# A change to a kernel

A Trainium2 kernel in raw Bass for eight cores. Each change is traced through the code before it is run; then its result is given, and at the end why.

## The inputs

From the reference program:

~~~python
kernel_name = 'mk_macaron_d1_jaxref_4096_70c49c'
~~~

The reference program's inputs, by name, type and shape, before any split over the cores:

~~~text
L0_attn_x: float32 [2, 4096, 4096]
L0_attn_Wq: float32 [4096, 4096]
L0_attn_Wk: float32 [128, 4096]
L0_attn_Wv: float32 [128, 4096]
L0_attn_Wo: float32 [4096, 4096]
L0_ffn_W_base: float32 [4096, 4096]
L0_ffn_b_base: float32 [4096]
L0_ffn_W_router: float32 [8, 4096]
L0_ffn_A: float32 [8, 16, 4096]
L0_ffn_B: float32 [8, 4096, 16]
~~~

## The kernel

This version passes the check below. Parts that the changes do not touch are left out, as marked.

~~~python
import numpy as np
import concourse.bass as bass
import concourse.mybir as mybir
from concourse.bass_utils import run_bass_kernel_spmd
from contextlib import ExitStack
F32 = mybir.dt.float32
BF16 = mybir.dt.bfloat16
AX = mybir.AxisListType
ALU = mybir.AluOpType
ACT = mybir.ActivationFunctionType
D = 4096
NC = 32
H = 32
DH = 128
OWN = 1024
EXT = 1536
NKC = EXT // 128
SCALE = 1.0 / float(np.sqrt(128.0))
EPS = 1e-5
AW = 56784
PE, ACE, DVE, POOL, SP = "tensor", "scalar", "vector", "gpsimd", "sync"
ENGS = (SP, POOL, ACE, DVE, PE)
class Prog:
    def __init__(self):
        self.ops = {e: [] for e in ENGS}
        self.cnt = {e: 0 for e in ENGS}
    def emit(self, e, fn, waits=(), inc=True):
        self.ops[e].append((fn, tuple(t for t in waits if t is not None), e if inc else None, 1))
        if inc:
            self.cnt[e] += 1
        return (e, self.cnt[e])
    def dma(self, e, sem, out, in_, waits=()):
        self.cnt.setdefault(sem, 0)
        self.cnt[sem] += 16
        self.ops[e].append((lambda q, o=out, i=in_: q.dma_start(out=o, in_=i),
                            tuple(t for t in waits if t is not None), sem, 16))
        return (sem, self.cnt[sem])
    def drain(self, e=DVE):
        self.ops[e].append((lambda v: v.drain(), (), None, 0))
    def now(self, e):
        return (e, self.cnt[e]) if self.cnt[e] else None
def resh(ap, shape):
    names = [chr(97 + i) for i in range(len(shape))]
    return ap.rearrange("p (" + " ".join(names) + ") -> p " + " ".join(names),
                        **{n: s for n, s in zip(names, shape)})
class Region:
    def __init__(self, t, off, words):
        self.t, self.off, self.end = t, off, off + words
    def f32(self, words, shape=None):
        o = self.off
        self.off += words
        assert self.off <= self.end, (self.off, self.end)
        ap = self.t[:, o:o + words]
        return resh(ap, shape) if shape else ap
    def bf16(self, n, shape=None):
        ap = self.f32((n + 1) // 2).bitcast(BF16)
        return resh(ap, shape) if shape else ap
    def sub(self, words):
        o = self.off
        self.off += words
        assert self.off <= self.end, (self.off, self.end)
        return Region(self.t, o, words)
    def again(self):
        return Region(self.t, self.off, self.end - self.off)
def build():
    nc = bass.Bass("TRN2", target_bir_lowering=False, dynamic_dma_scratch_size=2048)
    dt = lambda n, s, d=F32, k="ExternalInput": nc.dram_tensor(n, s, d, kind=k).ap()
    xp_h = dt("xp", [12, 128, NC * 128])
    xr_h = dt("xr", [3, NC, 128, 512])
    wb_h = dt("wb", [NC, 128, D])
# ... lines 71 to 75 left out
    wr_h = dt("wr", [128, NC * 8])
    bs_h = dt("bs", [128, D])
    bb_h = dt("bb", [128, NC])
    cos_h = dt("cosx", [3, 128, 512])
    sin_h = dt("sinx", [3, 128, 512])
    a01_h = dt("a01", [128, 16])
    vm_h = dt("vm", [128, NKC])
    eye_h = dt("eye", [128, 128])
    out_h = dt("out", [2, NC, 128, 512], F32, "ExternalOutput")
    x1h = dt("x1h", [3, NC, 128, 512], F32, "Internal")
    x2h = dt("x2h", [2, NC, 128, 512], F32, "Internal")
    ctx = ExitStack()
    E = ctx.enter_context
    arena = E(nc.sbuf_tensor("arena", [128, AW], F32))
    PS = E(nc.psum_tensor("PS", [128, 4096], F32))
    bank = lambda b: PS[:, b * 512:(b + 1) * 512]
    bankh = lambda b: PS[:, b * 512:(b + 1) * 512].bitcast(BF16)
    pr = Prog()
    root = Region(arena, 0, AW)
    cst = root.sub(1488)
    XCR = [root.sub(8192) for _ in range(3)]
    OR = root.sub(16384)
    WR = [root.sub(2048) for _ in range(3)]
    SGR = root.sub(4096)
    KVR = root.sub(4096)
    xc = [r.again().bf16(NC * 512, (NC, 512)) for r in XCR]
    wring = [r.bf16(NC * 128, (NC, 128)) for r in WR]
    stg_r = SGR.again()
    stg = [stg_r.f32(2048) for _ in range(2)]
    idb = cst.bf16(128)
    onesb = cst.bf16(128)
    onesf = cst.f32(128)
    one1 = cst.f32(1)
    eps1 = cst.f32(1)
    eps4 = cst.f32(1)
    bh = cst.f32(NC)
    vmf = cst.f32(NKC)
    vmb = cst.bf16(NKC)
    a01 = cst.f32(16)
    eyef = cst.f32(128)
    rst = cst.f32(NC * 8)
    ltm = cst.f32(32, (4, 8))
    eq1 = cst.f32(32, (4, 8))
    eq2 = cst.f32(32, (4, 8))
    msk = cst.f32(32, (4, 8))
    m1 = cst.f32(4)
    m2 = cst.f32(4)
    dm = cst.f32(4)
    p1 = cst.f32(4)
    p2 = cst.f32(4)
    rcol = cst.f32(4)
    hwt = cst.bf16(512)
    msb = [cst.f32(128) for _ in range(2)]
    o1 = OR.again()
    ring_r = o1.sub(4736)
    ring = [ring_r.again().f32(4608)[:, k * 512:(k + 1) * 512] for k in range(9)]
    f_ar = ring_r.bf16(NC * 136, (NC, 136))
    f_sq = ring_r.bf16(NC * 128, (NC, 128))
    f_hs = ring_r.f32(512)
    f1 = dict(ar=f_ar,
              acc1=o1.f32(1536), acc2=o1.f32(1536))
    bbr = o1.sub(2048)
    f1["bb"] = bbr.again().bf16(D)
    csr = [bbr.f32(512) for _ in range(4)]
    hwr = o1.sub(768)
    f1["hw"] = hwr.bf16(EXT)
    rhr = o1.sub(1536)
    f1["rh"] = rhr.again().f32(1536)
    tabh = [rhr.f32(512) for _ in range(2)]
    xsr = o1.sub(2048)
    f1["xs"] = [xsr.f32(512) for _ in range(4)]
    tmr = o1.sub(1024)
    f1["tmp"] = [tmr.f32(512) for _ in range(2)]
    sqr = o1.sub(1024)
    f1["sqs"] = [sqr.again().f32(1024)[:, k * 512:(k + 1) * 512] for k in range(2)]
    vTb = [sqr.bf16(512) for _ in range(2)]
    OT = OR.again().bf16(2 * H * 512, (2, H, 512))
    ring2 = [OR.again().f32(8192)[:, k * 512:(k + 1) * 512] for k in range(16)]
    x1r = XCR[1].again()
    f2 = dict(ar=x1r.bf16(NC * 136, (NC, 136)), bb=x1r.bf16(D),
              xs=[x1r.f32(512) for _ in range(4)], tmp=[x1r.f32(512) for _ in range(2)],
              hw=x1r.bf16(OWN))
    kv2 = KVR.again()
    f2.update(acc1=kv2.f32(1024), acc2=kv2.f32(1024), sqs=[kv2.f32(512) for _ in range(2)],
              rh=kv2.f32(1024))
    kvr = KVR.again()
    krb = kvr.bf16(EXT)
    vext = kvr.bf16(NKC * 130, (NKC, 130))
    tab = [[kvr.f32(512) for _ in range(2)] for _ in range(2)]
    att = XCR[2].again()
    sgb = [att.bf16(3072) for _ in range(2)]
    rt1 = [att.f32(512) for _ in range(2)]
    rt2 = [att.f32(512) for _ in range(2)]
    qrb = [att.bf16(512) for _ in range(2)]
    utm = [att.f32(128) for _ in range(4)]
    obf = [att.bf16(128) for _ in range(8)]
    usm = [att.f32(8) for _ in range(2)]
    x2v = XCR[2].again().f32(8192)
    xbuf = [KVR.again().f32(4096), x2v[:, 0:4096], x2v[:, 4096:8192], SGR.again().f32(4096)]
    pr.dma(SP, "cst", eyef, eye_h)
    pr.dma(SP, "cst", bh, bb_h)
    pr.dma(SP, "cst", vmf, vm_h)
    pr.dma(SP, "cst", a01, a01_h)
    c_cst = pr.dma(SP, "cst", rst, wr_h)
    pr.emit(DVE, lambda v: v.memset(onesb, 1.0 / D))
    pr.emit(DVE, lambda v: v.memset(onesf, 1.0 / D))
    pr.emit(DVE, lambda v: v.memset(one1, 1.0))
    pr.emit(DVE, lambda v: v.memset(eps1, EPS))
    c_set = pr.emit(DVE, lambda v: v.memset(eps4, 4.0 * EPS))
    pr.emit(DVE, lambda v: v.tensor_copy(idb, eyef), [c_cst])
    pr.emit(DVE, lambda v: v.tensor_copy(vmb, vmf))
    pr.drain()
    c_con = pr.emit(DVE, lambda v: v.tensor_scalar(bh, bh, 0.5, None, ALU.mult))
    stg_free = [None, None]
    stg_n = [0]
    def stage(src, dst, extra=None, parts=1):
        k = stg_n[0] % 2
        stg_n[0] += 1
        g = pr.dma(SP, "stg%d" % k, stg[k], src, [stg_free[k]])
        s3 = resh(stg[k], (16, 128))
        c = None
        for j in range(parts):
            n = 16 // parts
            c = pr.emit(ACE, lambda a, d=dst[:, j * n:(j + 1) * n, :], s=s3[:, j * n:(j + 1) * n, :]:
                        a.activation(d, s, ACT.Copy), [g, extra] if j == 0 else [])
        stg_free[k] = c
        return c
    wt_n = [0]
    wt_done = {}
    def wtile(src, parts=1, half=None, k=None):
        if half in (None, 0):
            k = wt_n[0]
            wt_n[0] += 1
            wt_done[k] = {"tok": [None, None]}
        w = wring[k % 3]
        free = wt_done[k - 3].get("end") if k >= 3 else None
        if k >= 3:
            assert free is not None, k
        for hf in ((0, 1) if half is None else (half,)):
            wt_done[k]["tok"][hf] = stage(src[:, hf * 2048:(hf + 1) * 2048],
                                          w[:, hf * 16:(hf + 1) * 16, :],
                                          free if hf == 0 else None, parts)
        return k
    g_n = [0]
    bank_free = {}
    def kpart(wk, rhs_t, rdy=(), stop=False, chunks=range(NC), g=None, per=None):
        w = wring[wk % 3]
        tk = wt_done[wk]["tok"]
        if g is None:
            g = g_n[0]
            g_n[0] += 1
        b = g % 4
        tok = None
        for n, c in enumerate(chunks):
            ws = []
            if n == 0:
                ws = [tk[0], bank_free.get(b)] + list(rdy)
            if c == 16:
                ws = ws + [tk[1]]
            fin = (n == len(chunks) - 1)
            tok = pr.emit(PE, lambda t, c=c, b=b, w=w, n=n, fin=fin, r=rhs_t: t.matmul(
                bank(b), w[:, c, :], r[:, c, :], start=(n == 0), stop=(fin and stop)), ws, fin)
            if per is not None:
                per(n)
        return g, tok
    ar_free = [None, None]
    def aphase_piece(f, xct, p, rdy, lo=None):
        b = 4 + p // 2
        o = (p % 2) * 256
        tok = None
        for c in range(NC):
            ws = list(rdy) + [ar_free[p // 2]] if c == 0 else []
            tok = pr.emit(PE, lambda t, c=c, b=b, o=o, p=p: t.matmul(
                bank(b)[:, o:o + 136], xct[:, c, p * 128:(p + 1) * 128], f["ar"][:, c, :],
                start=(c == 0), stop=(c == NC - 1)), ws, c == NC - 1)
        return tok
    gt = {"d": None, "a": None, "pe": None}
    def gating(f, t, a_tok, r_tok, b6_free):
        arv = resh(PS[:, 4 * 512:6 * 512], (4, 256))
        rh = f["rh"][:, t * 512:(t + 1) * 512]
        tok = None
        for p in range(4):
            tok = pr.emit(PE, lambda q, p=p: q.matmul(
                bank(6)[:, p:p + 1], rh[0:1, p * 128:(p + 1) * 128], one1[0:1, 0:1],
                start=True, stop=True), [r_tok, b6_free, c_set] if p == 0 else [], p == 3)
        rc = pr.emit(ACE, lambda a: a.activation(rcol, bank(6)[:, 0:4], ACT.Copy), [tok, gt["d"]])
        pr.emit(DVE, lambda v: v.tensor_copy(ltm, arv[:, :, 128:136]), [a_tok])
        pr.drain()
        pr.emit(DVE, lambda v: v.reduce_max(m1, ltm, axis=AX.X))
        pr.drain()
        b8 = lambda x: x.unsqueeze(2).broadcast_to([128, 4, 8])
        pr.emit(DVE, lambda v: v.tensor_tensor(eq1, ltm, b8(m1), ALU.is_equal))
        pr.drain()
        pr.emit(DVE, lambda v: v.scalar_tensor_tensor(msk, eq1, -1e30, ltm, ALU.mult, ALU.add))
        pr.drain()
        pr.emit(DVE, lambda v: v.reduce_max(m2, msk, axis=AX.X))
        pr.drain()
        pr.emit(DVE, lambda v: v.tensor_tensor(eq2, msk, b8(m2), ALU.is_equal))
        pr.emit(DVE, lambda v: v.tensor_tensor(dm, m1, m2, ALU.subtract))
        pr.drain()
        d = pr.emit(DVE, lambda v: v.tensor_tensor(dm, dm, rcol, ALU.mult), [rc])
        pr.emit(ACE, lambda a: a.activation(p1, dm, ACT.Sigmoid, scale=2.0), [d])
        s = pr.emit(ACE, lambda a: a.activation(p2, dm, ACT.Sigmoid, scale=-2.0))
        pr.emit(DVE, lambda v: v.scalar_tensor_tensor(eq1, eq1, 2.0, b8(p1), ALU.mult, ALU.mult), [s])
        pr.emit(DVE, lambda v: v.scalar_tensor_tensor(eq2, eq2, 2.0, b8(p2), ALU.mult, ALU.mult))
        pr.drain()
        pr.emit(DVE, lambda v: v.tensor_tensor(eq1, eq1, eq2, ALU.add))
        pr.drain()
        h4 = resh(hwt, (4, 8, 16))
        tok = None
        for p in range(4):
            tok = pr.emit(DVE, lambda v, p=p: v.tensor_tensor(
                h4[:, p], resh(arv[:, p, 0:128], (8, 16)),
                eq1[:, p, :].unsqueeze(2).broadcast_to([128, 8, 16]), ALU.mult), [gt["pe"]] if p == 0 else [])
        gt["d"] = tok
        tp = None
        for p in range(4):
            tp = pr.emit(PE, lambda q, p=p: q.transpose(
                bankh(4)[:, p * 128:(p + 1) * 128], hwt[:, p * 128:(p + 1) * 128], idb),
                [tok] if p == 0 else [], p == 3)
        gt["pe"] = tp
        hw = pr.emit(ACE, lambda a: a.activation(
            f["hw"][:, t * 512:(t + 1) * 512], bankh(4)[:, 0:512], ACT.Copy), [tp])
        ar_free[0], ar_free[1] = hw, tok
        return hw
    def bpart(f, of, t, g, hw_tok):
        return pr.emit(PE, lambda q, b=g % 4: q.matmul(
            bank(b), f["bb"][:, of * 128:(of + 1) * 128], f["hw"][:, t * 512:(t + 1) * 512],
            start=False, stop=True), [hw_tok])
    ev_n = [0]
    xs_ld = {}
    xs_free = [[] for _ in range(4)]
    st_tok = {}
    def load_xs(f, n, src, extra=()):
        k = n % 4
        xs_ld[n] = pr.dma(SP, "xs%d" % k, f["xs"][k], src, list(xs_free[k]) + list(extra))
    acc_tok = {}
    tmp_free = [None, None]
    sqs_free = [None, None]
    def evac(f, kind, of, t, g, mm, dst, stat=True):
        n = ev_n[0]
        ev_n[0] += 1
# ... lines 318 to 320 left out
        b = g % 4
        if kind == "ffn":
            tm = f["tmp"][j]
            e = pr.emit(DVE, lambda v: v.tensor_tensor(
                tm, bank(b), f["rh"][:, t * 512:(t + 1) * 512], ALU.mult), [mm, xs_ld[n]])
            pr.drain()
            ev = pr.emit(DVE, lambda v: v.scalar_tensor_tensor(
                xs, tm, bh[:, of:of + 1], xs, ALU.add, ALU.add))
        else:
            e = ev = pr.emit(DVE, lambda v: v.tensor_tensor(xs, bank(b), xs, ALU.add), [mm, xs_ld[n]])
        bank_free[b] = e
        st = pr.dma(POOL, "st%d" % k, dst, xs, [ev])
        st_tok[(kind, of, t)] = st
        free = [st]
        if stat:
            a1 = f["acc1"][:, t * 512:(t + 1) * 512]
            a2 = f["acc2"][:, t * 512:(t + 1) * 512]
            s = f["sqs"][j]
            sq = pr.emit(ACE, lambda a: a.activation(s, xs, ACT.Square), [ev, sqs_free[j]])
            p = pr.emit(POOL, lambda q: q.tensor_tensor(a1, a1, xs, ALU.add), [ev, acc_tok.get((f is f2, t))])
            q2 = pr.emit(POOL, lambda q: q.tensor_tensor(a2, a2, s, ALU.add), [sq])
            acc_tok[(f is f2, t)] = q2
            sqs_free[j] = q2
            acc_tok[t] = q2
            free += [p, sq]
        xs_free[k] = free
        return ev
    xp_ld = {}
    xb_free = [None] * 4
    A0 = {}
    def xslot(i):
        return i % 3 if i < 8 else (0, 3)[i % 2]
    def load_piece(i):
        k = xslot(i)
        ex = [xb_free[k]]
        if k == 3:
            ex += [stg_free[0], stg_free[1]]
        xp_ld[i] = pr.dma(SP, "xp%d" % k, xbuf[k], xp_h[i], ex)
    hs_free = [None]
    msb_free = [None, None]
    b6_free = [None]
    b7_free = [None]
    sq_free = [None]
    mean_tok = {}
    ctr_tok = {}
    var_tok = {}
    ap_tok = {}
    def piece_mean(i):
        x = xbuf[xslot(i)]
        pr.emit(POOL, lambda q: q.tensor_tensor(f_hs, x[:, 0:512], x[:, 512:1024], ALU.add),
                [xp_ld[i], hs_free[0]])
        tok = pr.now(POOL)
        for k in range(2, 8):
            tok = pr.emit(POOL, lambda q, k=k: q.tensor_tensor(
                f_hs, f_hs, x[:, k * 512:(k + 1) * 512], ALU.add), [tok])
        mm = None
        for k in range(4):
            mm = pr.emit(PE, lambda t, k=k: t.matmul(
                bank(6)[:, 0:128], onesf, f_hs[:, k * 128:(k + 1) * 128], start=(k == 0), stop=(k == 3)),
                [tok, b6_free[0], c_set] if k == 0 else [], k == 3)
        hs_free[0] = mm
        j = i % 2
        mean_tok[i] = b6_free[0] = pr.emit(ACE, lambda a: a.activation(
            msb[j], bank(6)[:, 0:128], ACT.Copy), [mm, msb_free[j]])
    def piece_center(i):
        t, p = i // 4, i % 4
        k = xslot(i)
        x = resh(xbuf[k], (NC, 128))
        o = xc[t][:, :, p * 128:(p + 1) * 128]
        ws = [mean_tok[i], xp_ld[i]]
        if i == 8:
            ws += [xb_free[1], xb_free[2]]
        ctr_tok[i] = xb_free[k] = msb_free[i % 2] = pr.emit(DVE, lambda v, j=i % 2: v.tensor_tensor(
            o, x, msb[j].unsqueeze(1).broadcast_to([128, NC, 128]), ALU.subtract), ws)
        if k == 3:
            stg_free[0] = stg_free[1] = ctr_tok[i]
    def piece_var(i):
        t, p = i // 4, i % 4
        o = xc[t][:, :, p * 128:(p + 1) * 128]
        sq = pr.emit(ACE, lambda a: a.activation(f_sq, o, ACT.Square), [ctr_tok[i], sq_free[0]])
        mm = None
        for c in range(NC):
            mm = pr.emit(PE, lambda q, c=c, p=p: q.matmul(
                bank(7)[:, p * 128:(p + 1) * 128], onesb, f_sq[:, c, :],
                start=(c == 0), stop=(c == NC - 1)),
                [sq, b7_free[0]] if c == 0 else [], c == NC - 1)
        sq_free[0] = mm
        var_tok[i] = mm
    def rchain(f, t, src, tok):
        rh = f["rh"][:, t * 512:(t + 1) * 512]
        s = pr.emit(ACE, lambda a: a.activation(rh, src, ACT.Sqrt, bias=eps4, scale=4.0), [tok, c_set])
        r = pr.emit(DVE, lambda v: v.reciprocal(rh, rh), [s])
        return s, r
    load_piece(0)
    pr.emit(ACE, lambda a: a.activation(f1["ar"][:, :, 128:136], resh(rst, (NC, 8)), ACT.Copy), [c_cst])
    stage(wa_h[:, 0:2048], f1["ar"][:, 0:16, 0:128])
    ar_tok = stage(wa_h[:, 2048:4096], f1["ar"][:, 16:32, 0:128])
    load_piece(1)
    load_piece(2)
    W = {}
    W[0] = wtile(wb_h[0])
    memz = pr.emit(DVE, lambda v: v.memset(f1["acc1"], 0.0))
    memz = pr.emit(DVE, lambda v: v.memset(f1["acc2"], 0.0))
    pr.ops[POOL].append((lambda q: q.drain(), (memz,), None, 0))
    def piece_work(i):
        piece_center(i)
        ap_tok[i] = aphase_piece(f1, xc[i // 4], i % 4, [ctr_tok[i], ar_tok])
        piece_var(i)
    LD_AFTER = {4: 7, 5: 9, 6: 8, 8: 10, 9: 11}
    bb_tok = [None]
    piece_mean(0)
    for i in range(4):
        if i + 1 < 8:
            piece_mean(i + 1) if i + 1 in xp_ld else None
        piece_work(i)
        if i == 0:
            load_piece(3)
            W[1] = wtile(wb_h[1])
        if i == 1:
            load_piece(4)
            W[2] = wtile(wb_h[2])
        if i == 2:
            load_piece(5)
            stage(bs_h[:, 0:2048], resh(f1["bb"], (NC, 128))[:, 0:16, :])
            bb_tok[0] = stage(bs_h[:, 2048:4096], resh(f1["bb"], (NC, 128))[:, 16:32, :])
        if i == 3:
            load_piece(6)
    hw_tok = {}
    def tile_gate(t):
        s, r = rchain(f1, t, bank(7), var_tok[4 * t + 3])
        b7_free[0] = s
        hw_tok[t] = gating(f1, t, ap_tok[4 * t + 3], r, b6_free[0])
        b6_free[0] = pr.now(ACE)
    order = [(of, t) for t in range(3) for of in range(3)]
    order += [(of, t) for of in range(3, 29) for t in range(3)]
    order += [(of, t) for t in (2, 0, 1) for of in range(29, 32)]
    pos = {ot: n for n, ot in enumerate(order)}
    def f1_load(n):
        if n < len(order):
            of, t = order[n]
            load_xs(f1, n, xr_h[t, of])
    for n in range(4):
        f1_load(n)
    pend = []
    def f1_k(of, t, rdy=()):
        g, tok = kpart(W[of], xc[t], rdy)
        pend.append((of, t, g))
        return tok
    def f1_b():
        of, t, g = pend.pop(0)
        mm = bpart(f1, of, t, g, hw_tok[t] if of < 3 else None)
        evac(f1, "ffn", of, t, g, mm, x1h[t, of])
        f1_load(pos[(of, t)] + 4)
        return mm
    for t in range(3):
        nxt = list(range(4 * t + 4, 4 * t + 8)) if t < 2 else []
        rdy = [ctr_tok[4 * t + 3], bb_tok[0]]
        for of in range(3):
            if of == 0:
                tile_gate(t)
            wt_done[W[of]]["end"] = f1_k(of, t, rdy)
            if nxt and of < 3:
                i = nxt.pop(0)
                if i not in mean_tok:
                    piece_mean(i)
                if i + 1 < 12 and i + 1 in xp_ld and i + 1 not in mean_tok:
                    piece_mean(i + 1)
                piece_work(i)
                if i in LD_AFTER:
                    load_piece(LD_AFTER[i])
        while pend:
            f1_b()
        while nxt:
            i = nxt.pop(0)
            if i not in mean_tok:
                piece_mean(i)
            if i + 1 < 12 and i + 1 in xp_ld and i + 1 not in mean_tok:
                piece_mean(i + 1)
            piece_work(i)
            if i in LD_AFTER:
                load_piece(LD_AFTER[i])
    W[3] = wtile(wb_h[3])
    for of in range(3, 29):
        if of + 1 < 32:
            W[of + 1] = wtile(wb_h[of + 1])
        for t in range(3):
            tok = f1_k(of, t)
            f1_b()
        wt_done[W[of]]["end"] = tok
    W[30] = wtile(wb_h[30])
    W[31] = wtile(wb_h[31])
    rg_ld = {}
    rg_free = {}
    def ring_load(rg, n, src, extra):
        k = n % len(rg)
        rg_ld[n] = pr.dma(SP, "rg%d" % k, rg[k], src, [rg_free.get(k)] + list(extra))
    def bstats(f, t, extra=()):
        a1 = f["acc1"][:, t * 512:(t + 1) * 512]
        a2 = f["acc2"][:, t * 512:(t + 1) * 512]
        k1 = pr.emit(PE, lambda q: q.matmul(bank(6), onesf, a1, start=True, stop=True),
                     [acc_tok[t], b6_free[0]])
        k2 = pr.emit(PE, lambda q: q.matmul(bank(7), onesf, a2, start=True, stop=True), [b7_free[0]])
        m = b6_free[0] = pr.emit(ACE, lambda a: a.activation(a1, bank(6), ACT.Copy), [k1])
        q = pr.emit(ACE, lambda a: a.activation(a2, a1, ACT.Square), [k2, m])
        v = b7_free[0] = pr.emit(DVE, lambda v: v.tensor_tensor(a2, bank(7), a2, ALU.subtract), [q])
        return m, v
    def bcenter(f, t, c, n, rg, dst, mean_tok_, pe_tok):
        k = n % len(rg)
        o = dst[:, c, :]
        rg_free[k] = pr.emit(DVE, lambda v: v.tensor_tensor(
            o, rg[k], f["acc1"][:, t * 512:(t + 1) * 512], ALU.subtract),
            [rg_ld[n], mean_tok_, pe_tok])
        return rg_free[k]
    x1_tiles = (2, 0, 1)
    x1_seq = [(t, c) for t in x1_tiles for c in range(NC)]
    x1_n = [0]
    ar_last = hw_tok[2]
    def x1_load(k):
        for _ in range(k):
            n = x1_n[0]
            if n >= len(x1_seq):
                return
            t, c = x1_seq[n]
            ring_load(ring, n, x1h[t, c], [st_tok[("ffn", c, t)], ar_last, ctr_tok[11], sq_free[0]])
            x1_n[0] += 1
    bm = {}
    bv = {}
    ctr2 = {}
    xdone = {}
    def x1_center(a, b):
        for n in range(a, b):
            t, c = x1_seq[n]
            ctr2[(t, c)] = bcenter(f1, t, c, n, ring, xc[t], bm[t], xdone[t])
            x1_load(1)
    for t in (2,):
        for of in range(29, 32):
            tok = f1_k(of, t)
            f1_b()
        xdone[t] = tok
    x1_load(9)
    for of in range(29, 32):
        tok = f1_k(of, 0)
        f1_b()
        if of == 29:
            bm[2], bv[2] = bstats(f1, 2)
        lo = (of - 29) * 11
        x1_center(lo, min(32, lo + 11))
    xdone[0] = tok
    Wk = Wv = None
    for of in range(29, 32):
        tok = f1_k(of, 1)
        f1_b()
        wt_done[W[of]]["end"] = tok
        if of == 29:
            bm[0], bv[0] = bstats(f1, 0)
            Wk = wtile(wk_h)
        if of == 30:
            Wv = wtile(wv_h)
        if of == 31:
            WQ = {0: wtile(wq_h[0])}
# ... lines 581 to 587 left out
    r2_tok = {}
    evac_end = pr.now(DVE)
    def tables(t, j):
        a2 = f1["acc2"][:, t * 512:(t + 1) * 512]
        cs = csr[2 * j:2 * j + 2]
        pr.dma(SP, "cs%d" % j, cs[0], cos_h[t], [f1_end, cs_free[j]])
# ... lines 594 to 602 left out
    st_all = [st_tok[("ffn", 31, t)] for t in range(3)] + [st_tok[("ffn", 30, 1)], st_tok[("ffn", 29, 1)]]
    def rope(src, tb, dst, t1, t2, eng, ws, wadd=()):
        pr.emit(DVE, lambda v: v.tensor_tensor(t1, src, tb[0], ALU.mult), ws)
        pr.emit(DVE, lambda v: v.tensor_tensor(t2[0:64], src[64:128], tb[1][0:64], ALU.mult))
        e = pr.emit(DVE, lambda v: v.tensor_tensor(t2[64:128], src[0:64], tb[1][64:128], ALU.mult))
        if eng == DVE:
            pr.drain()
        return e, pr.emit(eng, lambda v: v.tensor_tensor(dst, t1, t2, ALU.add), [e] + list(wadd))
# ... lines 611 to 617 left out
        tok = None
# ... lines 619 to 628 left out
    def k_evac(t, tb):
        b = kv_bank[t][0]
        e, k = rope(bank(b), tb, krb[:, t * 512:(t + 1) * 512], f1["tmp"][0], f1["tmp"][1], DVE,
                    [kv_pe[(t, 0)], xb_free[0]])
        kv_free[b] = e
        kv_ev[(t, 0)] = k
    vtp = {}
    b7v = [None]
    def v_evac(t):
        b = kv_bank[t][1]
        j = t % 2
        kv_free[b] = pr.emit(DVE, lambda v: v.tensor_tensor(
            vTb[j], bank(b), f1["acc2"][:, t * 512:(t + 1) * 512], ALU.mult),
            [kv_pe[(t, 1)], acc_tok[1], vtp.get(j)])
# ... lines 643 to 673 left out
    NU = 2 * H
# ... lines 675 to 685 left out
    kv_done = []
    def q_mm(u, per=None):
        h, hf = u // 2, u % 2
        w = wring[WQ[h] % 3]
        tk = wt_done[WQ[h]]["tok"]
        b = u % 2
        tok = None
# ... lines 693 to 705 left out
    def q_rope(u):
        j = u % 2
        e, k = rope(bank(j), tab[u % 2], qrb[j], rt1[j], rt2[j], POOL,
                    [q_pe[u], q_rb.get(u - 2), tab_tok[u % 2]] + kv_done, [sc_ev.get((u - 2, 5))])
        q_ev[u] = e
        q_rb[u] = k
    def ext_slot(e):
        return 8 + e if e < 2 else (e - 2 if e < 10 else e)
    SB = [(2,), (3,), (4,), (5,), (0, 1), (6, 7)]
    def s_col(j, p):
        if 2 <= j <= 5:
            return (j - 2) * 512 + p * 128
        if j < 2:
            return 2048 + j * 256 + p * 128
        return 2560 + (j - 6) * 256 + (p - 2) * 128
    def score(u, k):
        hf = u % 2
# ... lines 723 to 725 left out
        tok = None
# ... lines 727 to 739 left out
        hf = u % 2
        b = 5 + p % 2
        base = 2 * (p // 2)
        tok = None
# ... lines 744 to 756 left out
    def combine(u, p):
        hf = u % 2
        b = 5 + p % 2
        U = bank(b)
# ... lines 761 to 764 left out
        Q = hf * 4 + p
# ... lines 766 to 780 left out
    def trans(u):
        h, hf = u // 2, u % 2
        tp = None
        for p in range(4):
            tp = pr.emit(PE, lambda q, p=p: q.transpose(
                bankh(7)[:, p * 128:(p + 1) * 128], obf[(u % 2) * 4 + p], idb),
                [cmb[(u, 3)], o_ev.get(u - 1), b7v[0]] if p == 0 else [], p == 3)
        tp_pe[u] = tp
        o_ev[u] = pr.emit(ACE, lambda a: a.activation(OT[:, hf, h, :], bankh(7)[:, 0:512], ACT.Copy),
                          [tp] + o_ws)
    o_ws = []
    def slot(u, filler):
        if u < NU:
            q_rope(u)
        def per(c):
            if u >= 1 and u - 1 < NU:
                if c == 0:
# ... lines 798 to 813 left out
    SC_AT = [13, 15, 18, 23, 26, 29]
# ... lines 815 to 829 left out
    WT = {}
    wo_g = {}
    def wo_k(of, t, rdy=(), per=None, chunks=range(NC), g=None):
        return kpart(WT[of], OT[:, t], rdy, stop=True, chunks=chunks, g=g, per=per)
    for u in range(NU):
        h, hf = u // 2, u % 2
# ... lines 836 to 846 left out
    g_n[0] = 0
    def fill_a(per):
        rd = [o_ev[NU - 4], q_ev[NU - 2]]
        wo_g[(0, 0)] = kpart(WT[0], OT[:, 0], rd, stop=False, chunks=range(0, 31), g=0, per=per)
    slot(u, fill_a)
    def fill_b(per):
        rd = [o_ev[NU - 3], q_ev[NU - 1]]
        wo_g[(0, 1)] = kpart(WT[0], OT[:, 1], rd, stop=False, chunks=range(0, 31), g=1, per=per)
    slot(NU, fill_b)
    att_pe = av_end[NU - 1]
    def last_h(t, g, tok):
        return pr.emit(PE, lambda q: q.matmul(bank(g), wring[WT[0] % 3][:, 31, :], OT[:, t, 31, :],
                                              start=False, stop=True), [tok])
# ... lines 860 to 876 left out
    def wo_load(n):
        if n < len(worder):
            of, t = worder[n]
            load_xs(f2, n, x1h[t, of])
# ... lines 881 to 888 left out
    def wo_group(of, t):
        g, mm = wo_k(of, t, [sb_free[2], sb_free[3]] if g_n[0] < 4 else [])
        evac(f2, "wo", of, t, g, mm, x2h[t, of])
        wo_load(wpos[(of, t)] + 4)
        return mm
    wstart = True
    for of in range(1, 29):
        if of + 2 < 32:
            pass
        tok = None
# ... lines 899 to 925 left out
    for of in range(29, 32):
        tok = wo_group(of, 0)
    o0_done = tok
    b6_free[0] = kv_free[5]
    b7_free[0] = o_ev[NU - 1]
    b6_free[0] = cmb[(NU - 1, 3)]
# ... lines 932 to 938 left out
    def x2_load(k):
        for _ in range(k):
            n = x2_n[0]
            if n >= len(x2_seq):
                return
            t, c = x2_seq[n]
            ring_load(ring2, n, x2h[t, c], [st_tok[("wo", c, t)], o0_done])
            x2_n[0] += 1
    def x2_center(a, b):
        for n in range(a, b):
            t, c = x2_seq[n]
            ctr3[(t, c)] = bcenter(f2, t, c, n, ring2, xc3[t], bm2[t], tp_pe[NU - 1])
            x2_load(1)
# ... lines 952 to 954 left out
    WF = {}
    for of in range(29, 32):
        tok = wo_group(of, 1)
# ... lines 958 to 963 left out
    ar_free[0] = kv_free[4]
    ar_free[1] = cmb[(NU - 1, 2)]
    rchain_tok = {}
    hw2 = {}
    def rchain2(t):
        a2 = f2["acc2"][:, t * 512:(t + 1) * 512]
        s, r = rchain(f2, t, a2, bv2[t])
        rchain_tok[t] = r
# ... lines 972 to 975 left out
    def f2_load(n):
        if n < len(forder):
            of, t = forder[n]
            load_xs(f2, base_n + n, x2h[t, of], [st_tok[("wo", of, t)]])
    for n in range(4):
        f2_load(n)
    pend2 = []
    def f2_k(of, t, chase=False):
        g, tok = None, None
        if chase:
            w = wring[WF[of] % 3]
            tk = wt_done[WF[of]]["tok"]
            g = g_n[0]
            g_n[0] += 1
            b = g % 4
            for c in range(NC):
                ws = [ctr3[(t, c)]]
                if c == 0:
                    ws += [tk[0], bank_free.get(b)]
                if c == 16:
                    ws += [tk[1]]
                tok = pr.emit(PE, lambda q, c=c, b=b: q.matmul(
                    bank(b), w[:, c, :], xc3[t][:, c, :], start=(c == 0), stop=False), ws, c == NC - 1)
        else:
            g, tok = kpart(WF[of], xc3[t])
        pend2.append((of, t, g))
        return tok
    def f2_b():
        of, t, g = pend2.pop(0)
        mm = bpart(f2, of, t, g, hw2[t] if of < 3 else None)
        evac(f2, "ffn", of, t, g, mm, out_h[t, of], stat=False)
        f2_load(fpos[(of, t)] + 4)
        return mm
    f2_k(0, 0, True)
    bm2[1], bv2[1] = bstats(f2, 1)
    rchain2(0)
    x2_center(32, 42)
    f2_k(1, 0)
    for p in range(4):
        at = aphase_piece(f2, xc3[0], p, [ar2_tok])
    hw2[0] = None
    x2_center(42, 50)
    f2_k(2, 0)
    hw2[0] = gating(f2, 0, at, rchain_tok[0], b6_free[0])
    b6_free[0] = pr.now(ACE)
    rchain2(1)
    x2_center(50, 64)
    wt_done[WF[0]]["end"] = f2_k(0, 1, True)
    WF[3] = wtile(wb_h[3])
    for _ in range(3):
        f2_b()
    wt_done[WF[1]]["end"] = f2_k(1, 1)
    WF[4] = wtile(wb_h[4])
    for p in range(4):
        at = aphase_piece(f2, xc3[1], p, [])
    wt_done[WF[2]]["end"] = f2_k(2, 1)
    hw2[1] = gating(f2, 1, at, rchain_tok[1], b6_free[0])
    first3 = f2_k(3, 0)
    pend2.insert(0, pend2.pop())
    f2_b()
    for _ in range(3):
        f2_b()
    for of in range(3, 32):
        for t in range(2):
            if (of, t) == (3, 0):
                continue
            tok = f2_k(of, t)
            f2_b()
        wt_done[WF[of]]["end"] = tok
        if of + 2 < 32:
            WF[of + 2] = wtile(wb_h[of + 2])
    sems = {s: E(nc.semaphore("s_" + s)) for s in pr.cnt}
    finals = [("st%d" % k, pr.cnt["st%d" % k]) for k in range(4)]
    with nc.Block() as block:
        def mk(e):
            def run(eng):
                seen = {}
                for fn, waits, sem, by in pr.ops[e]:
                    for (we, wv) in waits:
                        if we == e and e in (PE, DVE):
                            continue
                        if wv > 0 and seen.get(we, -1) < wv:
                            eng.wait_ge(sems[we], wv)
                            seen[we] = wv
                    ins = fn(eng)
                    if sem is not None:
                        ins.then_inc(sems[sem], by)
                if e == POOL:
                    for s, v in finals:
                        eng.wait_ge(sems[s], v)
            return run
        block.sync(mk(SP))
        block.gpsimd(mk(POOL))
        block.scalar(mk(ACE))
        block.vector(mk(DVE))
        block.tensor(mk(PE))
    return nc, ctx
def _rope_tables(pos):
    inv = 1.0 / (10000.0 ** (np.arange(0, DH, 2, dtype=np.float32) / np.float32(DH)))
    f = np.outer(pos.astype(np.float32), inv)
    cos = np.zeros((len(pos), DH), dtype=np.float32)
    sin = np.zeros((len(pos), DH), dtype=np.float32)
    cos[:, 0::2] = np.cos(f); cos[:, 1::2] = np.cos(f)
    sin[:, 0::2] = np.sin(f); sin[:, 1::2] = np.sin(f)
    return cos, sin
def _tiles(w):
    o, i = w.shape
    return np.ascontiguousarray(
        w.reshape(o // 128, 128, i // 128, 128).transpose(0, 3, 2, 1)).reshape(o // 128, 128, i)
def kernel(L0_attn_x, L0_attn_Wq, L0_attn_Wk, L0_attn_Wv, L0_attn_Wo,
           L0_ffn_W_base, L0_ffn_b_base, L0_ffn_W_router, L0_ffn_A, L0_ffn_B):
    x = np.asarray(L0_attn_x, np.float32)
    B, S, _ = x.shape
# ... lines 1089 to 1099 left out
        bb=np.ascontiguousarray(f(L0_ffn_b_base).reshape(NC, 128).T),
# ... lines 1101 to 1148 left out
~~~

## The check

Each version is built for the chip and then run in the instruction-level simulator with its race detector on. The run must end, and the outputs must be finite and agree with the reference within bounds. A version can fail by a data race, a semaphore race, a deadlock, NaN or inf, wrong values, a read of memory that it has not written, or a refusal by the build. The simulator fills memory that was never written with NaN and refuses most reads of bytes that still belong to an earlier tile.

## Change 1, to the kernel above

~~~diff
--- before.py
+++ after.py
@@ -130,8 +130,8 @@
     ring_r = o1.sub(4736)
     ring = [ring_r.again().f32(4608)[:, k * 512:(k + 1) * 512] for k in range(9)]
     f_ar = ring_r.bf16(NC * 136, (NC, 136))
-    f_sq = ring_r.bf16(NC * 128, (NC, 128))
-    f_hs = ring_r.f32(512)
+    f_dg = ring_r.f32(512)
+    f_vc = ring_r.f32(4)
     f1 = dict(ar=f_ar,
               acc1=o1.f32(1536), acc2=o1.f32(1536))
     bbr = o1.sub(2048)
@@ -172,20 +172,11 @@
     usm = [att.f32(8) for _ in range(2)]
     x2v = XCR[2].again().f32(8192)
     xbuf = [KVR.again().f32(4096), x2v[:, 0:4096], x2v[:, 4096:8192], SGR.again().f32(4096)]
-    pr.dma(SP, "cst", eyef, eye_h)
-    pr.dma(SP, "cst", bh, bb_h)
-    pr.dma(SP, "cst", vmf, vm_h)
-    pr.dma(SP, "cst", a01, a01_h)
-    c_cst = pr.dma(SP, "cst", rst, wr_h)
     pr.emit(DVE, lambda v: v.memset(onesb, 1.0 / D))
     pr.emit(DVE, lambda v: v.memset(onesf, 1.0 / D))
     pr.emit(DVE, lambda v: v.memset(one1, 1.0))
     pr.emit(DVE, lambda v: v.memset(eps1, EPS))
     c_set = pr.emit(DVE, lambda v: v.memset(eps4, 4.0 * EPS))
-    pr.emit(DVE, lambda v: v.tensor_copy(idb, eyef), [c_cst])
-    pr.emit(DVE, lambda v: v.tensor_copy(vmb, vmf))
-    pr.drain()
-    c_con = pr.emit(DVE, lambda v: v.tensor_scalar(bh, bh, 0.5, None, ALU.mult))
     stg_free = [None, None]
     stg_n = [0]
     def stage(src, dst, extra=None, parts=1):
@@ -250,15 +241,16 @@
                 start=(c == 0), stop=(c == NC - 1)), ws, c == NC - 1)
         return tok
     gt = {"d": None, "a": None, "pe": None}
-    def gating(f, t, a_tok, r_tok, b6_free):
-        arv = resh(PS[:, 4 * 512:6 * 512], (4, 256))
+    def rcolumn(f, t, r_tok, b6_free):
         rh = f["rh"][:, t * 512:(t + 1) * 512]
         tok = None
         for p in range(4):
             tok = pr.emit(PE, lambda q, p=p: q.matmul(
                 bank(6)[:, p:p + 1], rh[0:1, p * 128:(p + 1) * 128], one1[0:1, 0:1],
                 start=True, stop=True), [r_tok, b6_free, c_set] if p == 0 else [], p == 3)
-        rc = pr.emit(ACE, lambda a: a.activation(rcol, bank(6)[:, 0:4], ACT.Copy), [tok, gt["d"]])
+        return pr.emit(ACE, lambda a: a.activation(rcol, bank(6)[:, 0:4], ACT.Copy), [tok, gt["d"]])
+    def gating(f, t, a_tok, rc):
+        arv = resh(PS[:, 4 * 512:6 * 512], (4, 256))
         pr.emit(DVE, lambda v: v.tensor_copy(ltm, arv[:, :, 128:136]), [a_tok])
         pr.drain()
         pr.emit(DVE, lambda v: v.reduce_max(m1, ltm, axis=AX.X))
@@ -288,6 +280,8 @@
                 h4[:, p], resh(arv[:, p, 0:128], (8, 16)),
                 eq1[:, p, :].unsqueeze(2).broadcast_to([128, 8, 16]), ALU.mult), [gt["pe"]] if p == 0 else [])
         gt["d"] = tok
+        return tok
+    def gtrans(f, t, tok):
         tp = None
         for p in range(4):
             tp = pr.emit(PE, lambda q, p=p: q.transpose(
@@ -347,110 +341,120 @@
         return ev
     xp_ld = {}
     xb_free = [None] * 4
-    A0 = {}
-    def xslot(i):
-        return i % 3 if i < 8 else (0, 3)[i % 2]
+    SLOT = (0, 1, 2, 0, 1, 2, 0, 1, 0, 3, 0, 3)
     def load_piece(i):
-        k = xslot(i)
-        ex = [xb_free[k]]
-        if k == 3:
-            ex += [stg_free[0], stg_free[1]]
-        xp_ld[i] = pr.dma(SP, "xp%d" % k, xbuf[k], xp_h[i], ex)
-    hs_free = [None]
+        k = SLOT[i]
+        for hf in range(2):
+            ex = [stg_free[hf]] if k == 3 else [xb_free[k]]
+            xp_ld[(i, hf)] = pr.dma(SP, "xp%d%s" % (k, "ab"[hf]), xbuf[k][:, hf * 2048:(hf + 1) * 2048],
+                                    xp_h[i][:, hf * 2048:(hf + 1) * 2048], ex)
     msb_free = [None, None]
     b6_free = [None]
     b7_free = [None]
-    sq_free = [None]
+    cast_tok = {}
     mean_tok = {}
     ctr_tok = {}
-    var_tok = {}
     ap_tok = {}
+    def xsl(i, hf=None):
+        t, p = i // 4, i % 4
+        cs = slice(0, NC) if hf is None else slice(hf * 16, hf * 16 + 16)
+        return xc[t][:, cs, p * 128:(p + 1) * 128]
+    def piece_cast(i):
+        k = SLOT[i]
+        for hf in range(2):
+            x = resh(xbuf[k], (NC, 128))[:, hf * 16:hf * 16 + 16, :]
+            cast_tok[(i, hf)] = pr.emit(ACE, lambda a, x=x, hf=hf: a.activation(xsl(i, hf), x, ACT.Copy),
+                                        [xp_ld[(i, hf)]] + ([xb_free[1], xb_free[2]] if i == 8 else []))
     def piece_mean(i):
-        x = xbuf[xslot(i)]
-        pr.emit(POOL, lambda q: q.tensor_tensor(f_hs, x[:, 0:512], x[:, 512:1024], ALU.add),
-                [xp_ld[i], hs_free[0]])
-        tok = pr.now(POOL)
-        for k in range(2, 8):
-            tok = pr.emit(POOL, lambda q, k=k: q.tensor_tensor(
-                f_hs, f_hs, x[:, k * 512:(k + 1) * 512], ALU.add), [tok])
         mm = None
-        for k in range(4):
-            mm = pr.emit(PE, lambda t, k=k: t.matmul(
-                bank(6)[:, 0:128], onesf, f_hs[:, k * 128:(k + 1) * 128], start=(k == 0), stop=(k == 3)),
-                [tok, b6_free[0], c_set] if k == 0 else [], k == 3)
-        hs_free[0] = mm
+        for c in range(NC):
+            ws = [cast_tok[(i, c // 16)]] if c % 16 == 0 else []
+            if c == 0:
+                ws += [b6_free[0], c_set]
+            mm = pr.emit(PE, lambda t, c=c: t.matmul(
+                bank(6)[:, 0:128], onesb, xsl(i)[:, c, :], start=(c == 0), stop=(c == NC - 1)), ws, c == NC - 1)
         j = i % 2
-        mean_tok[i] = b6_free[0] = pr.emit(ACE, lambda a: a.activation(
-            msb[j], bank(6)[:, 0:128], ACT.Copy), [mm, msb_free[j]])
-    def piece_center(i):
-        t, p = i // 4, i % 4
-        k = xslot(i)
-        x = resh(xbuf[k], (NC, 128))
-        o = xc[t][:, :, p * 128:(p + 1) * 128]
-        ws = [mean_tok[i], xp_ld[i]]
-        if i == 8:
-            ws += [xb_free[1], xb_free[2]]
-        ctr_tok[i] = xb_free[k] = msb_free[i % 2] = pr.emit(DVE, lambda v, j=i % 2: v.tensor_tensor(
-            o, x, msb[j].unsqueeze(1).broadcast_to([128, NC, 128]), ALU.subtract), ws)
+        mean_tok[i] = b6_free[0] = pr.emit(DVE, lambda v: v.tensor_copy(msb[j], bank(6)[:, 0:128]), [mm])
+        pr.drain()
+        k = SLOT[i]
+        ctr_tok[i] = xb_free[k] = pr.emit(DVE, lambda v: v.tensor_tensor(
+            xsl(i), resh(xbuf[k], (NC, 128)), msb[j].unsqueeze(1).broadcast_to([128, NC, 128]), ALU.subtract))
         if k == 3:
             stg_free[0] = stg_free[1] = ctr_tok[i]
-    def piece_var(i):
+    def piece_ag(i):
         t, p = i // 4, i % 4
-        o = xc[t][:, :, p * 128:(p + 1) * 128]
-        sq = pr.emit(ACE, lambda a: a.activation(f_sq, o, ACT.Square), [ctr_tok[i], sq_free[0]])
-        mm = None
+        b = 4 + p // 2
+        o = (p % 2) * 256
+        tok = None
         for c in range(NC):
-            mm = pr.emit(PE, lambda q, c=c, p=p: q.matmul(
-                bank(7)[:, p * 128:(p + 1) * 128], onesb, f_sq[:, c, :],
-                start=(c == 0), stop=(c == NC - 1)),
-                [sq, b7_free[0]] if c == 0 else [], c == NC - 1)
-        sq_free[0] = mm
-        var_tok[i] = mm
+            ws = [ctr_tok[i], ar_tok, ar_free[p // 2], b7_free[0]] if c == 0 else []
+            pr.emit(PE, lambda q, c=c: q.matmul(
+                bank(b)[:, o:o + 136], xsl(i)[:, c, :], f1["ar"][:, c, :],
+                start=(c == 0), stop=(c == NC - 1)), ws, False)
+            tok = pr.emit(PE, lambda q, c=c: q.matmul(
+                bank(7)[:, p * 128:(p + 1) * 128], xsl(i)[:, c, :], xsl(i)[:, c, :],
+                start=(c == 0), stop=(c == NC - 1)), [], c == NC - 1)
+        ap_tok[i] = tok
     def rchain(f, t, src, tok):
         rh = f["rh"][:, t * 512:(t + 1) * 512]
         s = pr.emit(ACE, lambda a: a.activation(rh, src, ACT.Sqrt, bias=eps4, scale=4.0), [tok, c_set])
         r = pr.emit(DVE, lambda v: v.reciprocal(rh, rh), [s])
         return s, r
+    dg_free = [None]
+    hw_tok = {}
+    gate = {}
+    def gate_a(t):
+        G = resh(bank(7), (4, 128))
+        D4 = resh(f_dg, (4, 128))
+        d = b7_free[0] = pr.emit(DVE, lambda v: v.tensor_tensor(
+            D4, G, eyef.unsqueeze(1).broadcast_to([128, 4, 128]), ALU.mult), [ap_tok[4 * t + 3], dg_free[0]])
+        gate["dg"] = d
+        pr.drain()
+        vc = pr.emit(DVE, lambda v: v.reduce_sum(f_vc, D4, axis=AX.X))
+        sq = pr.emit(ACE, lambda a: a.activation(rcol, f_vc, ACT.Sqrt, bias=eps4, scale=4.0 / D), [vc, gt["d"]])
+        rc = pr.emit(DVE, lambda v: v.reciprocal(rcol, rcol), [sq])
+        pr.drain()
+        gate["hw"] = gating(f1, t, ap_tok[4 * t + 3], rc)
+    def gate_b(t):
+        mm = pr.emit(PE, lambda q: q.matmul(bank(6), onesf, f_dg, start=True, stop=True),
+                     [gate["dg"], b6_free[0]])
+        dg_free[0] = mm
+        s, r = rchain(f1, t, bank(6), mm)
+        b6_free[0] = s
     load_piece(0)
+    pr.dma(SP, "cst", eyef, eye_h)
+    pr.dma(SP, "cst", bh, bb_h)
+    pr.dma(SP, "cst", vmf, vm_h)
+    pr.dma(SP, "cst", a01, a01_h)
+    c_cst = pr.dma(SP, "cst", rst, wr_h)
+    piece_cast(0)
+    pr.emit(DVE, lambda v: v.tensor_copy(idb, eyef), [c_cst])
+    pr.emit(DVE, lambda v: v.tensor_copy(vmb, vmf))
+    pr.emit(DVE, lambda v: v.tensor_scalar(bh, bh, 0.5, None, ALU.mult))
+    memz = pr.emit(DVE, lambda v: v.memset(f1["acc1"], 0.0))
+    memz = pr.emit(DVE, lambda v: v.memset(f1["acc2"], 0.0))
+    pr.ops[POOL].append((lambda q: q.drain(), (memz,), None, 0))
+    W = {}
+    W[0] = wtile(wb_h[0])
+    piece_mean(0)
+    load_piece(1)
+    load_piece(2)
+    piece_cast(1)
+    piece_mean(1)
+    piece_cast(2)
+    piece_mean(2)
+    load_piece(3)
+    piece_cast(3)
+    piece_mean(3)
     pr.emit(ACE, lambda a: a.activation(f1["ar"][:, :, 128:136], resh(rst, (NC, 8)), ACT.Copy), [c_cst])
     stage(wa_h[:, 0:2048], f1["ar"][:, 0:16, 0:128])
     ar_tok = stage(wa_h[:, 2048:4096], f1["ar"][:, 16:32, 0:128])
-    load_piece(1)
-    load_piece(2)
-    W = {}
-    W[0] = wtile(wb_h[0])
-    memz = pr.emit(DVE, lambda v: v.memset(f1["acc1"], 0.0))
-    memz = pr.emit(DVE, lambda v: v.memset(f1["acc2"], 0.0))
-    pr.ops[POOL].append((lambda q: q.drain(), (memz,), None, 0))
-    def piece_work(i):
-        piece_center(i)
-        ap_tok[i] = aphase_piece(f1, xc[i // 4], i % 4, [ctr_tok[i], ar_tok])
-        piece_var(i)
-    LD_AFTER = {4: 7, 5: 9, 6: 8, 8: 10, 9: 11}
-    bb_tok = [None]
-    piece_mean(0)
-    for i in range(4):
-        if i + 1 < 8:
-            piece_mean(i + 1) if i + 1 in xp_ld else None
-        piece_work(i)
-        if i == 0:
-            load_piece(3)
-            W[1] = wtile(wb_h[1])
-        if i == 1:
-            load_piece(4)
-            W[2] = wtile(wb_h[2])
-        if i == 2:
-            load_piece(5)
-            stage(bs_h[:, 0:2048], resh(f1["bb"], (NC, 128))[:, 0:16, :])
-            bb_tok[0] = stage(bs_h[:, 2048:4096], resh(f1["bb"], (NC, 128))[:, 16:32, :])
-        if i == 3:
-            load_piece(6)
-    hw_tok = {}
-    def tile_gate(t):
-        s, r = rchain(f1, t, bank(7), var_tok[4 * t + 3])
-        b7_free[0] = s
-        hw_tok[t] = gating(f1, t, ap_tok[4 * t + 3], r, b6_free[0])
-        b6_free[0] = pr.now(ACE)
+    load_piece(4)
+    piece_cast(4)
+    W[1] = wtile(wb_h[1])
+    load_piece(5)
+    piece_cast(5)
+    W[2] = wtile(wb_h[2])
     order = [(of, t) for t in range(3) for of in range(3)]
     order += [(of, t) for of in range(3, 29) for t in range(3)]
     order += [(of, t) for t in (2, 0, 1) for of in range(29, 32)]
@@ -459,11 +463,9 @@
         if n < len(order):
             of, t = order[n]
             load_xs(f1, n, xr_h[t, of])
-    for n in range(4):
-        f1_load(n)
     pend = []
-    def f1_k(of, t, rdy=()):
-        g, tok = kpart(W[of], xc[t], rdy)
+    def f1_k(of, t, rdy=(), per=None):
+        g, tok = kpart(W[of], xc[t], rdy, per=per)
         pend.append((of, t, g))
         return tok
     def f1_b():
@@ -473,38 +475,58 @@
         f1_load(pos[(of, t)] + 4)
         return mm
     for t in range(3):
-        nxt = list(range(4 * t + 4, 4 * t + 8)) if t < 2 else []
-        rdy = [ctr_tok[4 * t + 3], bb_tok[0]]
-        for of in range(3):
-            if of == 0:
-                tile_gate(t)
-            wt_done[W[of]]["end"] = f1_k(of, t, rdy)
-            if nxt and of < 3:
-                i = nxt.pop(0)
-                if i not in mean_tok:
-                    piece_mean(i)
-                if i + 1 < 12 and i + 1 in xp_ld and i + 1 not in mean_tok:
-                    piece_mean(i + 1)
-                piece_work(i)
-                if i in LD_AFTER:
-                    load_piece(LD_AFTER[i])
-        while pend:
-            f1_b()
-        while nxt:
-            i = nxt.pop(0)
-            if i not in mean_tok:
-                piece_mean(i)
-            if i + 1 < 12 and i + 1 in xp_ld and i + 1 not in mean_tok:
-                piece_mean(i + 1)
-            piece_work(i)
-            if i in LD_AFTER:
-                load_piece(LD_AFTER[i])
+        n = 4 * t + 4
+        wt_done[W[0]]["end"] = f1_k(0, t, [ctr_tok[4 * t + 3]])
+        if t > 0:
+            for _ in range(3):
+                f1_b()
+        if t == 1:
+            piece_mean(n)
+            load_piece(10)
+        piece_ag(4 * t)
+        piece_ag(4 * t + 1)
+        if t == 0:
+            piece_mean(n)
+        wt_done[W[1]]["end"] = f1_k(1, t)
+        piece_ag(4 * t + 2)
+        piece_ag(4 * t + 3)
+        if t < 2:
+            piece_mean(n + 1)
+        if t == 1:
+            load_piece(11)
+            piece_cast(10)
+            piece_cast(11)
+        gate_a(t)
+        wt_done[W[2]]["end"] = f1_k(2, t, per=lambda c, t=t: gate_b(t) if c == 8 else None)
+        if t == 0:
+            load_piece(6)
+            piece_cast(6)
+            stage(bs_h[:, 0:2048], resh(f1["bb"], (NC, 128))[:, 0:16, :])
+            bb_tok = stage(bs_h[:, 2048:4096], resh(f1["bb"], (NC, 128))[:, 16:32, :])
+            load_piece(7)
+            piece_cast(7)
+            for n in range(4):
+                f1_load(n)
+        if t < 2:
+            piece_mean(4 * t + 6)
+        gtrans_t = gtrans(f1, t, gate["hw"])
+        hw_tok[t] = (ACE, max(gtrans_t[1], bb_tok[1]))
+        if t < 2:
+            piece_mean(4 * t + 7)
+        if t == 0:
+            for i in (8, 9):
+                load_piece(i)
+                piece_cast(i)
     W[3] = wtile(wb_h[3])
+    f1_k(3, 0)
+    for _ in range(3):
+        f1_b()
     for of in range(3, 29):
         if of + 1 < 32:
             W[of + 1] = wtile(wb_h[of + 1])
         for t in range(3):
-            tok = f1_k(of, t)
+            if (of, t) != (3, 0):
+                tok = f1_k(of, t)
             f1_b()
         wt_done[W[of]]["end"] = tok
     W[30] = wtile(wb_h[30])
@@ -541,7 +563,7 @@
             if n >= len(x1_seq):
                 return
             t, c = x1_seq[n]
-            ring_load(ring, n, x1h[t, c], [st_tok[("ffn", c, t)], ar_last, ctr_tok[11], sq_free[0]])
+            ring_load(ring, n, x1h[t, c], [st_tok[("ffn", c, t)], ar_last, dg_free[0]])
             x1_n[0] += 1
     bm = {}
     bv = {}
@@ -1016,8 +1038,9 @@
     hw2[0] = None
     x2_center(42, 50)
     f2_k(2, 0)
-    hw2[0] = gating(f2, 0, at, rchain_tok[0], b6_free[0])
-    b6_free[0] = pr.now(ACE)
+    rc2 = rcolumn(f2, 0, rchain_tok[0], b6_free[0])
+    b6_free[0] = rc2
+    hw2[0] = gtrans(f2, 0, gating(f2, 0, at, rc2))
     rchain2(1)
     x2_center(50, 64)
     wt_done[WF[0]]["end"] = f2_k(0, 1, True)
@@ -1029,7 +1052,9 @@
     for p in range(4):
         at = aphase_piece(f2, xc3[1], p, [])
     wt_done[WF[2]]["end"] = f2_k(2, 1)
-    hw2[1] = gating(f2, 1, at, rchain_tok[1], b6_free[0])
+    rc2 = rcolumn(f2, 1, rchain_tok[1], b6_free[0])
+    b6_free[0] = rc2
+    hw2[1] = gtrans(f2, 1, gating(f2, 1, at, rc2))
     first3 = f2_k(3, 0)
     pend2.insert(0, pend2.pop())
     f2_b()
~~~

### Trace

1. Hunks in diff order.
   - `ring_r`: `f_sq` and `f_hs` go; `f_dg` (512 words) and `f_vc` (4) arrive.
   - The constant DMAs, `idb`, `vmb` and the `bh` halving move after `load_piece(0)`; one drain and the name `c_con` go.
   - `gating` splits into `rcolumn`, `gating` and `gtrans`.
   - Pieces load as two halves on `xp%da/b`. ScalarE casts them into `xc`, PE takes the mean in bank 6, and DVE copies `msb` and centres. `SLOT` replaces `xslot`.
   - `piece_ag` interleaves the A product (banks 4/5) with a Gram product (bank 7).
   - `gate_a` forms `f_dg`, `f_vc`, `rcol` and the gates; `gate_b` forms `rh` through bank 6.
   - The prologue and the t loop are reordered; `f1_k(3, 0)` is issued early.
   - `x1_load` waits on `dg_free[0]`. f2 calls the split gating functions.

2. Space in `ring_r`: `f_ar` takes 32*136/2 = 2176 words, and 2176 + 512 + 4 = 2692 of 4736. The later ring (4608 words) overlays all three. `ar_last` is `hw_tok[2]`, which follows the transposes, the gates and `ap_tok[11]`, so `f_ar` and `f_vc` are finished with. `dg_free[0]` is the PE read of `f_dg`. Closed.

3. Constants: `c_cst` is assigned before both of its printed users. `idb` waits on it, and the DVE ops behind wait with it, so `bh` has been loaded. `bh` is next read in `evac`, many drains later. `eyef` is read in `gate_a`, also behind the `c_cst` wait.

4. Piece flow for i = 0: the halves land in slot 0, the casts wait on `xp0a` and `xp0b`, and the mean matmuls wait on `cast_tok[(0,0)]` at c = 0 and `cast_tok[(0,1)]` at c = 16. The DVE copy of bank 6 waits on the last matmul, a drain follows, then the centre op overwrites `xc[0]`. Both casts and the PE reads precede that overwrite. `xb_free[0]` is the centre op, which also lies behind the casts, so it covers every reader of the slot.

5. Slots by hand: 3 waits for ctr 0, 4 for ctr 1, 5 for ctr 2, 6 for ctr 3, 7 for ctr 4, 8 for ctr 6 and 10 for ctr 8. Each centre is emitted before its load. `piece_cast(8)` writes `XCR[2]`, which overlays slots 1 and 2; it waits on ctr 7 and ctr 5, their last users. Piece 9 uses slot 3, the staging memory, and waits per half on `stg_free`. Piece 11 waits for ctr 9. The next `stage` call is `W[3]`, after ctr 11. No overlap and no circular wait appears.

6. Are the written bits harmed by interleaving in `piece_ag`? The two open groups are in different banks: 4 or 5, and 7. Within a bank the groups run one after another, and `first_mm` clears bits, not data, as the Trainium skill's PSUM page states. Bank 7 uses 4*128 = 512 columns, one bank. Reuse waits on `b7_free` and `ar_free`.

7. Arithmetic: the diagonal of the Gram product is each token's sum of squares. `rcol` = 1/sqrt(4*sum/D + 4eps), as before. `onesf` times `f_dg` gives the variance broadcast to all partitions, and `rchain` applies the same scaling. The values agree in form. `reduce_sum` follows a drain, `f_vc` and `rcol` cross to ScalarE and back by semaphore, and a drain follows the reciprocal of `rcol`.

8. Bank 6: the mean copy, `gate_b` and the `rchain` sqrt pass `b6_free` along. `gate_b` is issued inside the `kpart` group at c == 8, but into a different bank, so the open sum in banks 0 to 3 is untouched.

9. Group banks: t = 0 uses g 0 to 2. `f1_k(0, 1)` is g 3, then three evacuations free banks 0 to 2. `f1_k(3, 0)` is g 9 in bank 1, last held by g 5 = (2, 1), evacuated at t = 2. Pops match `order`, and `wt_done` ends exist for `W[3]` and `W[4]`. No hang here.

10. Who orders `rh` before `evac`? Formerly `tile_gate` ran `rchain` and then `gating`, whose drains stood between `v.reciprocal(rh, rh)` and the first `evac`. Now `gate_b` emits that reciprocal after all of `gating`. The emitter drops DVE's waits on itself: `if we == e and e in (PE, DVE): continue`. So only a drain, or a chain through another engine, can order it. The Trainium skill's VectorE page says that issue order does not make a same-engine read-after-write safe.
    - t = 0: after `gate_b(0)` comes `piece_mean(6)`, with its `pr.drain()`. Readers of `rh[:, 0:512]` come later. Closed.
    - t = 1: `piece_mean(10)` and its drain come next. Closed.
    - t = 2: both `if t < 2` calls are skipped, and `gtrans` emits only PE and ScalarE work. `W[3]` stages through ScalarE, and `f1_k(3, 0)` is PE. Then `f1_b()` pops (0, 2), and `evac` emits `v.tensor_tensor(tm, bank(b), f["rh"][:, 1024:1536], ALU.mult)`. In DVE's stream this is the op directly after the reciprocal writing words 1024 to 1535 of `rh`.

11. Does another wait close it? The `evac` op waits on `mm` and `xs_ld[n]`. `mm` waits for `hw_tok[2]`, which reaches back to `gate["hw"]`, a DVE count below that of the reciprocal. ScalarE's sqrt precedes the reciprocal but does not wait for it. `f1_k(3, 0)` waits on `bank_free` of an older evacuation. `xs_ld` for order position 6 depends on the evacuation at position 2. None carries the reciprocal's count. The drain inside `evac` stands after this read. Lines 318 to 320 of `evac` are left out; the printed body still needs `k`, `j` and `xs` defined, which accounts for three lines, but their text is unseen.

12. Remaining: in f2, `rchain2(0)` is followed by `gating` with drains, and `rchain2(1)` by centres and t = 0 evacuations that contain drains. Those are ordered. Left-out users of `c_con`, `sq_free` or `var_tok` cannot be judged.

13. Weighing: loads, slots, banks and formulas close. One access stays open on every schedule: at t = 2 DVE reads `rh` straight after writing it, with neither drain nor semaphore. The other changed DVE read-after-write pairs traced have a drain. The forecast is a race report on `rh`; stale values would be the second form of the same fault.

Verdict before the run: it fails with a data race (chance of passing: 17 in 100).

### Result

The version failed with a data race.

~~~text
RaceCondition: Single-core race (core 0)
READ(arena) without proper synchronization with prior op WRITE(arena) which is DVE instruction #103, but this READ is only synchronized with DVE instructions through #102.
Prior Instruction I-5224 : DVE Reciprocal out=[dt.float32@arena_set+37712:[[56784, 128], [1, 512]]] in=[dt.float32@arena_set+37712:[[56784, 128], [1, 512]]]  update:S[s_vector]++1
Current Instruction I-5227 : DVE TensorTensor out=[dt.float32@arena_set+40272:[[56784, 128], [1, 512]]] in=[dt.float32@PS_set+1024:[[4096, 128], [1, 512]], dt.float32@arena_set+37712:[[56784, 128], [1, 512]]] op=AluOpType.mult  update:S[s_vector]++1
~~~

## Trying a fix

Steps 10 and 11 found it. Offset 37712 is `rh` word 1024 (`rhr` starts at 36688), so #103 is the reciprocal of `gate_b(2)`; the multiply into 40272, `f1["tmp"][0]`, is covered only through #102. A DVE drain after that reciprocal has to separate them; in `gate_b` it serves every t.

~~~diff
--- before.py
+++ after.py
@@ -421,4 +421,5 @@
         dg_free[0] = mm
         s, r = rchain(f1, t, bank(6), mm)
+        pr.drain()
         b6_free[0] = s
     load_piece(0)
~~~

The drain stands directly behind the reciprocal in DVE's stream, ahead of every `evac` that reads `rh`, also at t = 2. It adds no semaphore count and no wait on another engine, so tokens and banks stay as they are and no deadlock can come from it. In f2, printed drains already separate the reciprocals from their DVE readers. The risk left is a second fault behind this one, in the attention part or in left-out lines that use the removed names. Chance of passing: 85 in 100.

The patched version passed the check.

The run confirms the predicted cure in the simulator; the patched version was not run on a chip. The patch cures the fault, since the drain stands between the reciprocal and the next DVE read of `rh`. At t = 0 and t = 1 it is not needed, since `piece_mean` already brings a drain before the next read of `rh`. In f2 drains cover the DVE readers, but the PE read in `rcolumn` is ordered by its wait on `r_tok`. The printed code shows no other place to mend.

## Why change 1 failed

A DVE op that reads what an earlier DVE op wrote needs a drain or a semaphore chain between them to pass this check. The Trainium skill's VectorE page warns that such a read can be stale when nothing separates the two ops, and names a semaphore as one remedy; the race message reports the unordered read, and the patched run shows that a drain orders it. Before the change the drains of `gating` stood between the reciprocal and `evac`.

Chip harm is unclear and not run: the page measured other op pairs, and here transposes, a ScalarE copy and a matmul probably give the reciprocal time to finish, without guaranteeing it.

The trace in hindsight. The forecast was right. Steps 10 and 11 decided it and hold: step 10 found the missing drain at t = 2, and step 11 that the chain through `mm` stops below the reciprocal's count. Steps 11 and 12 touch left-out lines: the message confirms that nothing in `evac` orders the pair. The patched version, which adds only the drain, settles the doubts about left-out users of `c_con`, `sq_free` and `var_tok` as far as the check reaches, and supports the slot and bank closings of steps 5, 6, 8 and 9.

To carry over. When a DVE write is moved behind the block whose drains used to follow it, find the next DVE reader in every loop trip, the last above all, where a conditional call that carried the drain may be skipped.
